# A change to a kernel

A Trainium2 kernel in raw Bass. Each change is traced through the code before it is run; then its result is given, and at the end why.

## The inputs

From the reference program:

~~~python
kernel_name = 'mk_recurrent_d2_jaxref_r8_d0f701'
~~~

The reference program's inputs, by name, type and shape:

~~~text
L0_attn_q: float32 [2, 1024, 256]
L0_attn_Wq: float32 [256, 2048]
L0_attn_bq: float32 [2048]
L0_attn_Wk: float32 [256, 128]
L0_attn_bk: float32 [128]
L0_attn_Wv: float32 [256, 128]
L0_attn_bv: float32 [128]
L0_attn_Wo: float32 [2048, 256]
L0_attn_bo: float32 [256]
L0_ffn_router_weight: float32 [64, 256]
L0_ffn_e_bias: float32 [64]
L0_ffn_w_gate: float32 [64, 256, 88]
L0_ffn_w_up: float32 [64, 256, 88]
L0_ffn_w_down: float32 [64, 88, 256]
L0_ffn_sh_gate: float32 [256, 88]
L0_ffn_sh_up: float32 [256, 88]
L0_ffn_sh_down: float32 [88, 256]
L1_attn_weight_qkv: float32 [384, 256]
L1_attn_weight_proj: float32 [256, 256]
L1_ffn_w_fc: float32 [1024, 256]
L1_ffn_w_proj: float32 [256, 1024]
~~~

## The kernel

This version passes the check below. Parts that the changes do not touch are left out, as marked.

~~~python
from contextlib import ExitStack
import concourse.bass as bass
from concourse import mybir
F32 = mybir.dt.float32
F16 = mybir.dt.float16
I32 = mybir.dt.int32
I16 = mybir.dt.int16
ACT = mybir.ActivationFunctionType
ALU = mybir.AluOpType
AX = mybir.AxisListType
P = 128
BATCH, SEQ, D = 2, 1024, 256
NTOK = BATCH * SEQ
NT = NTOK // P
KH = D // P
HQ, DH = 16, 128
NE, FF, TOPK, GROUPS, TOPG = 64, 88, 8, 8, 4
# ... lines 18 to 24 left out
FF1 = 4 * D
QB = 128.0
EPS_LN, EPS_Q = 1e-5, 1e-6
SA, SB = 8, 16
GE = 16
NG = NE // GE
HT = NT // 2
# ... lines 32 to 34 left out
XR = 8
WG = 2
# ... lines 37 to 62 stand in the diff
    return [(k // STEPS, k % STEPS) for k in range(max(done, 0), max(now, 0))]
FC = 4
# ... lines 65 to 68 left out
AHEAD = 3
WSCALE = 256.0
QKV_PARTS = ((slice(0, REP1 * HD1), WSCALE * 0.5 / HD1 ** 0.5), (slice(REP1 * HD1, GS1), WSCALE))
def build(nc, q, router, Wkv, Wo, shared, sd, wgu_d, wdn_d, wqkv, wpo, wpo4, wfc, wpj, out):
# ... lines 73 to 75 left out
    acc_d = [nc.dram_tensor(f"acc_d{i}", (NTOK + P, D), F32, kind="Internal").ap() for i in range(2)]
    tok_v = tok_d.rearrange("(t p) d -> p t d", p=P)
    acc_v = [a.rearrange("(t p) d -> p t d", p=P) for a in acc_d]
    with ExitStack() as ctx:
        def sb(name, shape, dt=F32):
            return ctx.enter_context(nc.sbuf_tensor(name, shape, dt))
        def sem(name):
            return ctx.enter_context(nc.semaphore(name))
        two = [ctx.enter_context(nc.psum_tensor(f"two{i}", [P, 1024], F32)) for i in range(4)]
        def bk_(i):
            return two[i // 2][:, (i % 2) * 512:(i % 2) * 512 + 512]
        x = sb("x", [P, NT, D])
        xr = sb("xr", [P, NT, D + NE])
        xn, s_sig = xr[:, :, 0:D], xr[:, :, D:D + NE]
# ... lines 90 to 93 left out
        wpjT = sb("wpjT", [P, FF1 // P, D], F16)
# ... lines 95 to 98 left out
        WoS = sb("WoS", [P, D])
# ... lines 100 to 109 left out
        ones16 = sb("ones16", [P, P], F16)
# ... lines 111 to 114 left out
        rstd = sb("rstd", [P, NT])
        nmr, lnt = [sb(n, [P, NT]) for n in ("nmr", "lnt")]
# ... lines 117 to 131 left out
        A = sb("A", [P, 8192])
        xT = A[:, 0:4096].rearrange("p (t k n) -> p t k n", t=NT, k=KH)
        Wo_s = A[:, 4096:8192].rearrange("p (h n) -> p h n", h=HQ)
# ... lines 135 to 139 left out
        s0 = A[:, 4096:8192].rearrange("p (t d) -> p t d", t=NT)
        F = sb("F", [P, 14848])
# ... lines 142 to 161 left out
        v_i = F[:, 13314:13826].bitcast(I16).rearrange("p (g t e) -> p g t e", g=NG, t=NT)
# ... lines 163 to 175 left out
        acc1 = F[:, 10752:14848].rearrange("p (t d) -> p t d", t=NT)
# ... lines 177 to 194 left out
        W = sb("W", [P, 8192])
# ... lines 196 to 206 left out
        tot = W[:, 0:4096].rearrange("p (t d) -> p t d", t=NT)
# ... lines 208 to 221 left out
        ld_x = [sem(f"ld_x{c}") for c in range(4)]
        ld_w0 = sem("ld_w0")
        ld_kv = sem("ld_kv")
        ld_w1 = sem("ld_w1")
        ld_wo = sem("ld_wo")
        ld_w2 = sem("ld_w2")
        ld_sh = sem("ld_sh")
        ld_e = [sem(f"ld_e{r}") for r in range(WR)]
        consts, ident_ready, zero_ready = sem("consts"), sem("ident_ready"), sem("zero_ready")
        pool_seq = sem("pool_seq")
# ... lines 232 to 239 stand in the diff
            "xT_ps", "xT_ready", "logits_ps", "tanh_ready", "bks_ready")]
        kv_ps, kv_ready, vt_ps, v_ready, gsum_ready, gw_ps, gw_ready, tern_ready, wq_hi_ready, wq_lo_ready = [sem(n) for n in (
            "kv_ps", "kv_ready", "vt_ps", "v_ready", "gsum_ready", "gw_ps", "gw_ready", "tern_ready", "wq_hi_ready", "wq_lo_ready")]
        sel_ready, pos_ps, pos_act, hot_a_ready, tid_ready, hot_ready, slot_ps, slot_l_ready, idx_ps, idxE_ready = [
            sem(n) for n in ("sel_ready", "pos_ps", "pos_act", "hot_a_ready", "tid_ready", "hot_ready", "slot_ps", "slot_l_ready",
                             "idx_ps", "idxE_ready")]
        sgu_ps, stanh_ready, shT_ready, sdn_ps, sy_ready, acc_init = [sem(n) for n in (
            "sgu_ps", "stanh_ready", "shT_ready", "sdn_ps", "sy_ready", "acc_init")]
        xg_ld = [sem(f"xg_ld{r}") for r in range(XR)]
        xgT_ps, xgT_ready, gu_ps, gtanh_ready, h_ready, hT_ps, hT_ready, y_ps, y_ready = [sem(n) for n in (
            "xgT_ps", "xgT_ready", "gu_ps", "gtanh_ready", "h_ready", "hT_ps", "hT_ready", "y_ps", "y_ready")]
        y_added = [sem(f"y_added{i}") for i in range(2)]
        acc_ld = [sem(f"acc_ld{i}") for i in range(NP)]
        sc_ps, nmax_ready, probs_ready, pT_ps, pT_act, pT_dve, o_ps, oT_ready, wo_ps, s0_ready = [sem(n) for n in (
            "sc_ps", "nmax_ready", "probs_ready", "pT_ps", "pT_act", "pT_dve", "o_ps", "oT_ready", "wo_ps", "s0_ready")]
        acc_ready, gated_ready, gate_ready, silu_ready, x1_ready, xh_ready, xT1_ps, xT_hi_ready, xT_lo_ready = [
            sem(n) for n in ("acc_ready", "gated_ready", "gate_ready", "silu_ready", "x1_ready", "xh_ready", "xT1_ps",
                             "xT_hi_ready", "xT_lo_ready")]
        scale_ready, qkv_ps, kv_ready1, own_ready, prod_ready, dif_ready, td_ready, tdv_ready, attT_ps, attT_ready, s1_ps, s1_used = [
            sem(n) for n in ("scale_ready", "qkv_ps", "kv_ready1", "own_ready", "prod_ready", "dif_ready", "td_ready",
                             "tdv_ready", "attT_ps", "attT_ready", "s1_ps", "s1_used")]
        cs_ps, wpj2_ready, wpo_ready, fc_ps, gelu_ready, sq_ready, sqsum_ready, zhalf_ready, hi_ready, lo_ready = [
            sem(n) for n in ("cs_ps", "wpj2_ready", "wpo_ready", "fc_ps", "gelu_ready", "sq_ready", "sqsum_ready",
                             "zhalf_ready", "hi_ready", "lo_ready")]
        v_in, root_ready = sem("v_in"), sem("root_ready")
        z_ps, ztanh_ready, zu_ready, out_ready, out_last, out_stored = [sem(n) for n in (
            "z_ps", "ztanh_ready", "zu_ready", "out_ready", "out_last", "out_stored")]
        def pair(a, p):
            return a.rearrange("p (s i) d -> p s i d", s=2)[:, :, p, :]
        def heads(a):
            return a.unsqueeze(2).to_broadcast([P, NKV1, REP1, HD1])
# ... lines 271 to 281 stand in the diff
            return bk_(2 + n % 3)
        def q_cols(w, cols):
            return w[:, :, :].rearrange("p k (g c) -> p (k g) c", c=GS1)[:, :, cols]
# ... lines 285 to 288 left out
        def _(sp):
            for c in range(4):
                sp.dma_start(x[:, 4 * c:4 * c + 4, :], x_v[:, 4 * c:4 * c + 4, :]).then_inc(ld_x[c], 16)
                if c == 0:
                    sp.dma_start(router_s[:, :], router).then_inc(ld_w0, 16)
            sp.dma_start(Wkv_s, Wkv).then_inc(ld_kv, 16)
            sp.dma_start(A[:, 4096:8192], Wo).then_inc(ld_wo, 16)
# ... lines 296 to 298 left out
            def load_experts(g):
                r = g % WR
                sp.dma_start(ring[r][:, 0:704], wgu_d[g]).then_inc(ld_e[r], 16)
                sp.dma_start(ring[r][0:FF, 704:1216], wdn_d[g]).then_inc(ld_e[r], 16)
# ... lines 303 to 309 stand in the diff
                    sp.dma_start(tok_d[NTOK:NTOK + P, :], xr[:, 0, :]).then_inc(xn_stored, 16)
                    sp.dma_start(shared_s[:, :], shared).then_inc(ld_sh, 16)
                    sp.dma_start(sdn, sd).then_inc(ld_sh, 16)
# ... lines 313 to 317 left out
            for g in range(WR, NE // WG):
                sp.wait_ge(y_ps, WG * (g - WR + 1))
                load_experts(g)
                if g - WR in (9, 11):
                    m = (g - WR - 9) // 2
                    if m == 0:
                        sp.wait_ge(acc_init, 2 * 16)
                        sp.wait_ge(den_ready, 1)
                    sp.dma_start((wfc_s, wpj_s)[m], (wfc, wpj)[m]).then_inc(ld_w1, 16)
                if g - WR == 13:
                    sp.wait_ge(slot_ps, NG)
# ... lines 329 to 340 stand in the diff
                for q_ in range(GT):
                    t = p + NP * q_
                    if p == LAST:
                        sp.wait_ge(out_last, q_ + 1)
                    sp.dma_start(out_v[:, t, :], x[:, t, :]).then_inc(out_stored, 16)
            sp.wait_ge(out_stored, 16 * NT)
        @block.gpsimd
        def _(pool):
            step = [0]
            def then(ins):
                step[0] += 1
                ins.then_inc(pool_seq, 1)
                pool.wait_ge(pool_seq, step[0])
# ... lines 354 to 371 left out
            def root(c):
                cols = slice(4 * c, 4 * c + 4)
                pool.wait_ge(ln1_var, c + 1)
                pool.tensor_tensor(rstd[:, cols], lnv[:, cols], expo[:, 0:4], ALU.pow).then_inc(ln1_pow, 1)
# ... lines 376 to 387 left out
            then(pool.affine_select(out=maskA[:, :], in_=ones[:, 0:SA], compare_op=ALU.is_ge, fill=0.0,
                                    base=0, pattern=[[-GE, SA]], channel_multiplier=1))
            then(pool.affine_select(out=maskA[:, :], in_=maskA[:, :], compare_op=ALU.is_ge, fill=0.0,
                                    base=GE - 1, pattern=[[GE, SA]], channel_multiplier=-1))
            then(pool.memset(nv[:, :], 1.0))
# ... lines 393 to 405 stand in the diff
                pool.indirect_dma_start(out=xg[n % XR], out_offset=None, in_=tok_d[:, :],
                                        in_offset=bass.IndirectOffsetOnAxis(ap=idxE[:, n:n + 1], axis=0))\
                    .then_inc(xg_ld[n % XR], 16)
            pool.wait_ge(idxE_ready, 1)
            pool.wait_ge(xn_stored, 3 * 16)
# ... lines 411 to 413 left out
            for n in range(NE):
                if n + XR - 1 < NE:
                    if (n + XR - 1) % GE == 0:
                        pool.wait_ge(idxE_ready, (n + XR - 1) // GE + 1)
                    gather(n + XR - 1)
                pool.wait_ge(y_ready, n + 1)
                if n >= 2:
                    pool.wait_ge(y_added[n % 2], 16 * (n // 2))
                pool.indirect_dma_start(out=acc_d[n % 2][:, :],
                                        out_offset=bass.IndirectOffsetOnAxis(ap=idxE[:, n:n + 1], axis=0),
                                        in_=ysb[n % YS], in_offset=None, compute_op=ALU.add)\
                    .then_inc(y_added[n % 2], 16)
            def total(p):
                pool.wait_ge(acc_ld[p], 32)
                then(pool.tensor_tensor(pair(tot, p), pair(tot, p), pair(acc1, p), ALU.add))
# ... lines 429 to 438 stand in the diff
                if p:
                    pool.wait_ge(attT_ps, p)
# ... lines 441 to 443 left out
            def finish(p):
                pool.wait_ge(s1_used, GT * p + GT)
                pool.tensor_tensor(pair(x, p), pair(x, p), zu, ALU.add).then_inc(out_ready, 1)
# ... lines 447 to 449 left out
                pool.tensor_tensor(ny[:, c], nv[:, c], expo[:, c], ALU.pow).then_inc(root_ready, 1)
# ... lines 451 to 457 stand in the diff
                    roots(p)
                if 0 < p + AHEAD < NP:
                    add_gated(p + AHEAD)
# ... lines 461 to 463 left out
        def _(sc):
            step = [0]
            def then(ins):
                step[0] += 1
                ins.then_inc(act, 1)
                sc.wait_ge(act, step[0])
            sc.wait_ge(ln1_var, 1)
            sc.activation(rstd[:, 0:4], lnv[:, 0:4], ACT.Sqrt).then_inc(ln1_std, 1)
            sc.wait_ge(zero_ready, 1)
            sc.activation(warm[:, :], warm[:, :], ACT.Tanh)
# ... lines 474 to 480 stand in the diff
                    .then_inc(xT_ready, 1)
            def take_tanh(h):
                sc.wait_ge(logits_ps, h + 1)
                sc.activation(s_sig[:, HT * h:HT * h + HT, :], bk_(2 + h).rearrange("p (t e) -> p t e", t=HT), ACT.Tanh,
                              scale=0.5).then_inc(tanh_ready, 1)
            def sigmoid(h):
                sc.wait_ge(sc_ready, h + 1)
                sc.activation(s_sig[:, HT * h:HT * h + HT, :], s_sig[:, HT * h:HT * h + HT, :], ACT.Copy, bias=0.5, scale=0.5)\
                    .then_inc(sig_ready, 1)
            norm(0)
# ... lines 491 to 497 stand in the diff
                if t == HT + 2:
                    sigmoid(0)
# ... lines 500 to 508 left out
            def take_v(c):
                sc.wait_ge(vt_ps, c + 1)
                sc.activation(v[:, 4 * c:4 * c + 4, :], bk_(c % 2).rearrange("p (t d) -> p t d", t=4), ACT.Copy)\
                    .then_inc(v_ready, 1)
            def number(g, t0, t1):
                sc.wait_ge(hot_a_ready, g + 1)
                for t in range(t0, t1):
# ... lines 516 to 532 stand in the diff
                sc.wait_ge(sgu_ps, c + 1)
# ... lines 534 to 536 left out
            def shared_out(c, j):
                sc.wait_ge(sdn_ps, 2 * c + j + 1)
# ... lines 539 to 550 stand in the diff
                    sc.wait_ge(pT_ps, 2 * (t - 1))
                sc.activation(probs[t % 2], two[2][:, :], ACT.Exp, bias=nmax[:, t:t + 1], scale=1.0,
                              accum_out=rsum[:, t:t + 1]).then_inc(probs_ready, 1)
            def attention_step(t, step):
                if step == 0:
                    sc.wait_ge(pT_ps, 2 * t + 1)
                    if t >= 2:
                        sc.wait_ge(o_ps, t - 1)
                    sc.activation(probT[t % 2][:, 0:4, :], bk_(0).rearrange("p (i j) -> p i j", i=4), ACT.Copy)\
                        .then_inc(pT_act, 1)
                elif step == 2 and t + 1 < NT:
                    exps(t + 1)
                elif step == 3:
                    sc.wait_ge(o_ps, t + 1)
                    if t >= 2:
                        sc.wait_ge(wo_ps, t - 1)
                    sc.activation(oT[t % 2], bk_(1)[:, 0:P], ACT.Copy).then_inc(oT_ready, 1)
            def turn(n):
# ... lines 569 to 571 left out
                sc.activation(xgT[n % 2], bk_(2)[:, 0:D].rearrange("p (k n) -> p k n", k=KH), ACT.Copy)\
                    .then_inc(xgT_ready, 1)
            def take_h(n):
                sc.wait_ge(hT_ps, n + 1)
                if n >= 2:
                    sc.wait_ge(y_ps, n - 1)
                sc.activation(hT[n % 2], hT_bank[n % 2], ACT.Copy).then_inc(hT_ready, 1)
            turn(0)
            for n in range(NE):
# ... lines 581 to 584 left out
                    sc.wait_ge(h_ready, n - 1)
# ... lines 586 to 591 stand in the diff
                    shared_gate(UP_AT[n])
                if n == START - 1:
                    exps(0)
                for step_ in beside(n):
# ... lines 596 to 599 left out
                if n == SUM_AT - 2:
                    sc.wait_ge(ld_w1, 32)
                    sc.wait_ge(slot_ps, NG)
# ... lines 603 to 606 left out
                if n == SUM_AT:
                    sc.wait_ge(gw_ps, 1)
                    sc.activation(gwv[:, :], bk_(3)[:, 0:2], ACT.Copy, scale=1.0 / (FF1 * D)).then_inc(gw_ready, 1)
                if n == WAT:
                    sc.wait_ge(ld_w2, 48)
                    for cols, scale in QKV_PARTS:
# ... lines 613 to 624 stand in the diff
                    sc.wait_ge(x1_ready, p - 2)
                for q_ in range(GT):
                    t = p + NP * q_
                    sc.activation(tg[p % 2][:, q_, :], tot[:, t, :], ACT.Tanh, scale=half_rden[:, t:t + 1]).then_inc(gate_ready, 1)
            def high_x(p):
# ... lines 630 to 633 left out
                sc.activation(xT_hi, bk_(0).rearrange("p (k n) -> p k n", k=KH), ACT.Copy).then_inc(xT_hi_ready, 1)
# ... lines 635 to 648 left out
            def high(p, j):
                if p >= 2:
                    sc.wait_ge(z_ps, p - 1)
                sc.activation(hiT[p % 2][:, 512 * j:512 * j + 512], fc_bank(FC * p + j), ACT.Copy).then_inc(hi_ready, 1)
# ... lines 653 to 697 left out
        def _(ve):
# ... lines 699 to 703 left out
            def then(ins):
                ve.wait_ge(dve, mark(ins))
            def inverse(c):
                cols = slice(4 * c, 4 * c + 4)
                y = rstd[:, cols]
                if c == 0:
                    ve.wait_ge(ln1_std, 1)
                    then(ve.reciprocal(y, y))
                else:
                    ve.wait_ge(ln1_pow, c)
# ... lines 714 to 717 left out
                ve.scalar_tensor_tensor(out=nmr[:, cols], in0=mv[:, cols, 0], scalar=-1.0, in1=y, op0=ALU.mult, op1=ALU.mult)\
                    .then_inc(rstd_ready, 1)
            for c in range(4):
# ... lines 721 to 729 left out
                ve.tensor_scalar(lnv[:, 4 * c:4 * c + 4], mv[:, 4 * c:4 * c + 4, 1], EPS_LN, None, ALU.add).then_inc(ln1_var, 1)
            ve.wait_ge(ld_w0, 16)
            ve.tensor_scalar(eb_b, eb_b, 2.0, 1.0, ALU.mult, ALU.add).then_inc(bks_ready, 1)
# ... lines 733 to 741 stand in the diff
                    ve.wait_ge(shT_ready, c)
                then(ve.scalar_tensor_tensor(out=sh_a, in0=sh_t[c % 2], scalar=1.0, in1=bk_(4)[0:FF, :], op0=ALU.add, op1=ALU.mult))
# ... lines 744 to 790 left out
            def select(g0, g1):
                es = slice(GE * g0, GE * g1)
                then(ve.tensor_scalar(sel16[:, es, :], s_rep[:, :, es].rearrange("p t e -> p e t"), BIG / 2, None, ALU.is_ge))
                ve.tensor_tensor_scan(cum16[:, es, :].rearrange("p e t -> p (e t)"), keep16[:, es, :].rearrange("p e t -> p (e t)"),
                                      sel16[:, es, :].rearrange("p e t -> p (e t)"), 0.0, ALU.mult, ALU.add).then_inc(sel_ready, 1)
# ... lines 796 to 801 stand in the diff
            def take_projected(t):
                ve.wait_ge(wo_ps, t + 1)
                u = ORDER[t]
                then(ve.scalar_tensor_tensor(out=s0[:, u, :], in0=bk_(1)[:, 0:D], scalar=rinv[:, t:t + 1], in1=bo_b,
                                             op0=ALU.mult, op1=ALU.add))
                ve.tensor_scalar(s0[:, u, :], s0[:, u, :], rden[:, u:u + 1], None, ALU.mult).then_inc(s0_ready, 1)
            def attention_step(t, step):
# ... lines 809 to 818 stand in the diff
                    ve.wait_ge(pT_ps, 2 * t + 2)
                    if t >= 2:
                        ve.wait_ge(o_ps, t - 1)
                    ve.tensor_copy(probT[t % 2][:, 4:8, :], bk_(0).rearrange("p (i j) -> p i j", i=4)).then_inc(pT_dve, 1)
                elif step == 3:
                    ve.wait_ge(probs_ready, t + 1)
                    then(ve.tensor_scalar(rsum[:, t:t + 1], rsum[:, t:t + 1], 2.0, None, ALU.mult))
                    then(ve.reciprocal(rinv[:, t:t + 1], rsum[:, t:t + 1]))
# ... lines 827 to 838 left out
            def number(g):
                ve.wait_ge(hot_a_ready, g + 1)
                for t in range(ACT_T, NT):
                    ins = ve.tensor_scalar(hot_a[:, t], hot_a[:, t], tid[:, t:t + 1], None, ALU.mult)
                ins.then_inc(hot_ready, 1)
            def later_table(g, part):
                if part == 0:
                    ve.wait_ge(pos_act, 1 if g == 1 else 2)
# ... lines 847 to 856 stand in the diff
                                      diag[:, :].unsqueeze(1).to_broadcast([P, SB, GE]), ALU.mult))
                then(ve.tensor_reduce(slotR[:, :], slot_m, AX.X, ALU.add))
                ve.tensor_tensor(slot_l, slotR[:, :].unsqueeze(1).to_broadcast([P, SA, SB]),
                                 maskA[:, :].unsqueeze(2).to_broadcast([P, SA, SB]), ALU.mult)\
                    .then_inc(slot_l_ready, 1)
            def take_indices(g):
                ve.wait_ge(idx_ps, g + 1)
                got = slot_out(g)[:, 0:GE]
                then(ve.tensor_scalar(empty[:, :], got, 0.5, trash[:, 0:1], ALU.is_lt, ALU.mult))
                ve.scalar_tensor_tensor(out=idxE[:, GE * g:GE * g + GE], in0=got, scalar=-1.0, in1=empty[:, :],
                                        op0=ALU.add, op1=ALU.add).then_inc(idxE_ready, 1)
            ve.wait_ge(pos_ps, 1)
            then(ve.tensor_copy(v_i[:, 0], pos(0).rearrange("p (e t) -> p t e", t=NT)))
            masks(0)
# ... lines 871 to 878 stand in the diff
            shared_product(0)
            def weights_sum():
# ... lines 881 to 886 left out
                ve.tensor_scalar(half_rden[:, :], rden[:, :], 0.5, None, ALU.mult).then_inc(den_ready, 1)
# ... lines 888 to 892 left out
            def put(n):
                ve.wait_ge(y_ps, n + 1)
                if n >= YS:
                    ve.wait_ge(y_added[n % 2], 16 * (n // 2 - 1))
                ve.tensor_scalar(ysb[n % YS], bk_(3)[:, 0:D], xg[n % XR][:, D + n:D + n + 1], 0.5, ALU.mult, ALU.mult)\
                    .then_inc(y_ready, 1)
# ... lines 899 to 903 left out
            def ternarise(m, c):
# ... lines 905 to 909 left out
                ins.then_inc(tern_ready, 1)
                ve.wait_ge(tern_ready, 2 * m + c + 1)
            def low_weights():
                ve.wait_ge(wq_hi_ready, 2)
                for cols, scale in QKV_PARTS:
                    ve.scalar_tensor_tensor(out=q_cols(wqT_lo, cols), in0=q_cols(wqkv_s, cols), scalar=scale,
                                            in1=q_cols(wqT_hi, cols), op0=ALU.mult, op1=ALU.subtract).then_inc(wq_lo_ready, 1)
                ve.wait_ge(ld_w2, 48)
                by_head = wpo4_s.rearrange("p (r n) -> p n r", r=REP1)
                ve.tensor_reduce(wpoS[0][0:KV1, :], by_head[0:KV1], AX.X, ALU.add).then_inc(wpo_ready, 1)
                then(ve.tensor_reduce(wpoS[1][KV1:2 * KV1, :], by_head[KV1:2 * KV1], AX.X, ALU.add))
                ve.tensor_scalar(wpoS[1][KV1:2 * KV1, :], wpoS[1][KV1:2 * KV1, :], 0.5, None, ALU.mult).then_inc(wpo_ready, 1)
            for n in range(NE):
# ... lines 923 to 930 left out
                if n in PRODUCT_AT:
# ... lines 932 to 941 stand in the diff
                    shared_weighed(4 * WEIGH_AT.index(n), 4 * WEIGH_AT.index(n) + 4)
                if n == START - 1:
                    top(0)
                for step_ in beside(n):
# ... lines 946 to 954 left out
            def centre_weights():
                ve.wait_ge(cs_ps, 1)
                ve.memset(wpj2[:, :, D:D + 1], 1.0)
                ve.scalar_tensor_tensor(out=wpj2[:, :, 0:D], in0=wpjT[:, :, :], scalar=float(FF1),
                                        in1=bk_(2)[:, 0:D].unsqueeze(1).to_broadcast([P, FF1 // P, D]), op0=ALU.mult,
                                        op1=ALU.subtract).then_inc(wpj2_ready, 1)
            def newton(p):
                c = root_cols(p)
                v, y, t_ = nv[:, c], ny[:, c], nt2[:, c]
                ve.wait_ge(root_ready, p + 3)
# ... lines 965 to 985 stand in the diff
                else:
                    ve.wait_ge(x1_first, 1)
                for q_ in range(GT):
                    last = mark(ve.bn_stats(st1[:, q_, :], x[:, p + NP * q_, :]))
# ... lines 990 to 1017 left out
            def products(p):
# ... lines 1019 to 1025 left out
                ve.scalar_tensor_tensor(out=own[p % 2][:, 1], in0=new[:, :, GS1 - HD1:GS1], scalar=scale,
                                        in1=own[p % 2][:, 0], op0=ALU.mult, op1=ALU.add).then_inc(own_ready, 1)
# ... lines 1028 to 1030 left out
            def score_difference(p):
                ve.wait_ge(prod_ready, p + 1)
                ve.tensor_reduce(dif[:, :].rearrange("p (g r) -> p g r", r=REP1), pr, AX.X, ALU.add).then_inc(dif_ready, 1)
            def low(p, j):
# ... lines 1035 to 1039 left out
                cols = slice(512 * j, 512 * j + 512)
                ve.tensor_tensor(loT[p % 2][:, cols], fc_bank(n), hiT[p % 2][:, cols], ALU.subtract).then_inc(lo_ready, 1)
            def sum_squares(p):
# ... lines 1043 to 1045 left out
                ve.tensor_reduce(sq1, sq.rearrange("p (j t b) -> p t j b", j=FC, b=2), AX.XY, ALU.add).then_inc(sqsum_ready, 1)
            def spreads(p):
# ... lines 1048 to 1052 left out
                ve.scalar_tensor_tensor(out=nv[:, 2 * GT:3 * GT], in0=st3[:, 1, :], scalar=EPS_Q, in1=msq[:, :],
                                        op0=ALU.add, op1=ALU.subtract).then_inc(v_in, 1)
# ... lines 1055 to 1059 left out
            def silu2(p):
                if p:
                    ve.wait_ge(out_ready, p)
                for q_ in range(GT):
                    ve.wait_ge(ztanh_ready, GT * p + q_ + 1)
                    ve.scalar_tensor_tensor(out=zu[:, q_, :], in0=tz[:, q_, :], scalar=1.0, in1=z_bank(q_)[:, 0:D],
                                            op0=ALU.add, op1=ALU.mult).then_inc(zu_ready, 1)
# ... lines 1067 to 1074 left out
            def close():
                for q_ in range(GT):
# ... lines 1077 to 1085 stand in the diff
                if p >= 0:
# ... lines 1087 to 1092 stand in the diff
                    low(p + 1, 0)
                if p >= -2:
# ... lines 1095 to 1099 left out
                if 0 <= p + 1 < NP:
                    products(p + 1)
                    low(p + 1, 1)
# ... lines 1103 to 1108 stand in the diff
                    first_sum()
                if 0 <= p + 1 < NP:
# ... lines 1111 to 1117 left out
        def _(pe):
            pe.wait_ge(ident_ready, 1)
            def logits(t):
                pe.wait_ge(xT_ready, t + 1)
                for k in range(KH):
                    ins = pe.matmul(bk_(2 + t // 8)[:, NE * (t % 8):NE * (t % 8) + NE], xT[:, t, k, :], rwT[:, k, :],
                                    start=(k == 0), stop=(k == KH - 1))
# ... lines 1125 to 1131 stand in the diff
                    ins = pe.transpose(bk_(t % 2)[:, P * k:P * k + P],
                                       xn[:, t, P * k:P * k + P], ident[:, :])
# ... lines 1134 to 1139 left out
            def turn_v(c):
                pe.wait_ge(kv_ready, 2 * c + 2)
                if c >= 2:
                    pe.wait_ge(v_ready, c - 1)
                for t in range(4):
                    at = P * (4 * c + t)
                    ins = pe.transpose(bk_(c % 2)[:, P * t:P * t + P], vT[:, at:at + P], ident[:, :])
                ins.then_inc(vt_ps, 1)
# ... lines 1148 to 1154 left out
            def values(c):
                if c >= 2:
                    pe.wait_ge(kv_ready, 2 * (c - 1))
                for k in range(KH):
                    ins = pe.matmul(bk_(5 + 2 * (c % 2)), Wv_s[:, k, :], xT[:, 4 * c:4 * c + 4, k, :], start=(k == 0),
                                    stop=(k == KH - 1))
                ins.then_inc(kv_ps, 1)
# ... lines 1162 to 1178 left out
            def positions(g0, g1):
                es = slice(GE * g0, GE * g1)
                out_ = bk_(0) if g1 - g0 == 2 else pos(g0)
                pe.matmul(out_, before16[:, :], sel16[:, es, :].rearrange("p e t -> p (e t)"), start=True, stop=False)
                return pe.matmul(out_, ones16[:, :], cum16[:, es, :].rearrange("p e t -> p (e t)"), start=False, stop=True)
            def slots(g):
                pe.wait_ge(hot_ready, g + 1)
                pe.wait_ge(tid_ready, ACT_T * (g + 1))
                for t in range(NT):
                    ins = pe.matmul(slot_out(g), hot_a[:, t].rearrange("p a e -> p (a e)"), hot_b[:, :, t, :],
                                    start=(t == 0), stop=(t == NT - 1))
                ins.then_inc(slot_ps, 1)
            def indices(g):
                pe.wait_ge(slot_l_ready, g + 1)
                pe.matmul(slot_out(g)[:, 0:GE], slot_l.rearrange("p a b -> p (a b)"), diag16[:, :], start=True, stop=True)\
                    .then_inc(idx_ps, 1)
# ... lines 1195 to 1197 left out
            values(0)
            keys(1)
# ... lines 1200 to 1232 stand in the diff
                    ins = pe.matmul(two[2][:, 512 * h:512 * h + 512], vT[:, rows], kT[:, at:at + 512],
                                    start=True, stop=True)
# ... lines 1235 to 1243 left out
                                       ident[:, :])
                ins.then_inc(pT_ps, 1)
# ... lines 1246 to 1262 stand in the diff
                    turn_probs(t, 1)
                elif step == 3:
                    pe.wait_ge(pT_act, t + 1)
# ... lines 1266 to 1271 stand in the diff
                    ins.then_inc(o_ps, 1)
            def turn(n):
                pe.wait_ge(xg_ld[n % XR], 16 * (n // XR + 1))
                if n:
                    pe.wait_ge(xgT_ready, n)
# ... lines 1277 to 1280 left out
            def up(n):
                pe.wait_ge(xgT_ready, n + 1)
# ... lines 1283 to 1293 left out
            def down(n):
                pe.wait_ge(hT_ready, n + 1)
                if n:
                    pe.wait_ge(y_ready, n)
                pe.matmul(bk_(3)[:, 0:D], hT[n % 2], wdn[(n // WG) % WR][:, n % WG, :], start=True, stop=True)\
                    .then_inc(y_ps, 1)
            pe.wait_ge(idxE_ready, 1)
            turn(0)
            for n in range(NE):
# ... lines 1303 to 1307 left out
                if n == SUM_AT:
                    pe.wait_ge(gsum_ready, 2)
                    pe.wait_ge(y_ready, n - 2)
                    pe.matmul(bk_(3)[:, 0:2], ones[:, :], gsum[:, :], start=True, stop=True).then_inc(gw_ps, 1)
# ... lines 1312 to 1327 stand in the diff
                    attention_step(*step_)
# ... lines 1329 to 1340 stand in the diff
                    pe.wait_ge(xT_lo_ready, p)
                for q_ in range(GT):
# ... lines 1343 to 1386 left out
            def down1(p, j):
# ... lines 1388 to 1391 left out
                for q_ in range(GT):
                    for c in (2 * j, 2 * j + 1):
                        at = PW * c + P * q_
                        for part in (hiT, loT):
                            pe.matmul(z_bank(q_)[:, 0:D + 1], part[p % 2][:, at:at + P], wpj2[:, c, 0:D + 1],
                                      start=(c == 0 and part is hiT), stop=(c == FF1 // P - 1 and part is loT))
            def square_sums(p):
                pe.wait_ge(sqsum_ready, p + 1)
# ... lines 1400 to 1407 stand in the diff
            pe.wait_ge(wpj2_ready, 1)
            for p in range(-1, NP):
                if p + 1 < NP:
# ... lines 1411 to 1464 left out
~~~

## The check

Each version is built for the chip and then run in the instruction-level simulator with its race detector on. The run must end, and the outputs must be finite and agree with the reference within bounds. A version can fail by a data race, a semaphore race, a deadlock, NaN or inf, wrong values, a read of memory that it has not written, or a refusal by the build. The simulator fills memory that was never written with NaN and refuses most reads of bytes that still belong to an earlier tile.

## Change 1, to the kernel above

~~~diff
--- before.py
+++ after.py
@@ -37,26 +37,24 @@
 WR = 5
 YS = 4
 STEPS = 4
-BESIDE = NT * STEPS
-START = 9
+START = 19
+LATE = 2
+BESIDE = (NT - LATE) * STEPS
 ACT_T = 10
-LN_ACT = 12
 SUM_AT, TERN_AT = 34, (38, 44, 50, 56)
 ZW0 = 544
 SC = 4
-DOWN_AT = {1: (0, 0), 2: (0, 1), 3: (1, 0), 4: (1, 1), 5: (2, 0), 6: (2, 1), 7: (3, 0), 8: (3, 1)}
-UP_AT = {1: 1, 3: 2, 5: 3}
-PRODUCT_AT = {2: 1, 4: 2, 6: 3}
-HOT_AT = {0: (1, 0), 1: (1, 1), 2: (1, 2), 3: (1, 3), 9: (2, 0), 10: (2, 1), 11: (2, 2), 13: (2, 3),
-          19: (3, 0), 20: (3, 1), 21: (3, 2), 23: (3, 3)}
-NUMBER_AT = {1: (1, 0), 2: (1, 1), 10: (2, 0), 11: (2, 1), 20: (3, 0), 21: (3, 1)}
-SLOTS_AT, SPREAD_AT, TURN_AT, TAKE_AT = 4, 5, 6, 7
-SLOTS_TILE = {2: 2, 5: 3}
-TURN_TILE = {3: 2, 6: 3}
-DEN_AT, WEIGH_AT = 8, (12, 14, 16, 18)
+DOWN_AT = {1: (0, 0), 2: (0, 1), 6: (1, 0), 7: (1, 1), 11: (2, 0), 12: (2, 1), 16: (3, 0), 17: (3, 1)}
+UP_AT = {3: 1, 8: 2, 13: 3}
+PRODUCT_AT = {4: 1, 9: 2, 14: 3}
+POS_AT = 1
+HOT_AT = {2: (1, 0), 3: (1, 1), 4: (1, 2), 7: (2, 0), 8: (2, 1), 9: (2, 2), 12: (3, 0), 13: (3, 1), 14: (3, 2)}
+NUMBER_AT = {2: (1, 0), 3: (1, 1), 7: (2, 0), 8: (2, 1), 12: (3, 0), 13: (3, 1)}
+SLOTS_AT, SPREAD_AT, TURN_AT, TAKE_AT = {5: 1, 10: 2, 15: 3}, {6: 1, 11: 2, 16: 3}, {7: 1, 12: 2, 17: 3}, {8: 1, 13: 2, 18: 3}
+DEN_AT, WEIGH_AT = 10, (18, 20, 22, 24)
 NP = NT // 2
 GT = 2
-WAT = 57
+WAT = 41
 ORDER = [p + NP * i for p in range(NP) for i in range(2)]
 def beside(n):
     done, now = (n - START) * BESIDE // (NE - START), (n + 1 - START) * BESIDE // (NE - START)
@@ -232,8 +230,8 @@
         wos_done = sem("wos_done")
         dve = sem("dve_seq")
         act = sem("act_seq")
-        ln1_var, ln1_std, ln1_pow, rstd_ready, xn_act, xn_dve, xn_stored, den_ready = [sem(n) for n in (
-            "ln1_var", "ln1_std", "ln1_pow", "rstd_ready", "xn_act", "xn_dve", "xn_stored", "den_ready")]
+        ln1_var, ln1_std, ln1_pow, rstd_ready, xn_ready, xn_stored, den_ready = [sem(n) for n in (
+            "ln1_var", "ln1_std", "ln1_pow", "rstd_ready", "xn_ready", "xn_stored", "den_ready")]
         sc_ready, sig_ready = sem("sc_ready"), sem("sig_ready")
         tot_first, silu_first, x1_first = sem("tot_first"), sem("silu_first"), sem("x1_first")
         xT_ps, xT_ready, logits_ps, tanh_ready, bks_ready = [sem(n) for n in (
@@ -271,11 +269,7 @@
         def pos(g):
             return bk_((2, 1, 0, 0)[g])[:, 256 * (g == 3):256 * (g == 3) + 256]
         def slot_out(g):
-            return bk_((6, 1, 4, 4)[g])[:, 0:SB * GE]
-        def xn_wait(eng, n):
-            eng.wait_ge(xn_act, min(n, LN_ACT))
-            if n > LN_ACT:
-                eng.wait_ge(xn_dve, n - LN_ACT)
+            return bk_((6, 1, 1, 1)[g])[:, 0:SB * GE]
         def z_bank(q):
             return bk_(5 + 2 * q)
         def fc_bank(n):
@@ -303,7 +297,7 @@
             sp.wait_ge(zero_ready, 1)
             clear(0)
             for h in range(2):
-                xn_wait(sp, HT * h + HT)
+                sp.wait_ge(xn_ready, HT * h + HT)
                 sp.wait_ge(sig_ready, h + 1)
                 sp.dma_start(tok_v[:, HT * h:HT * h + HT, :], xr[:, HT * h:HT * h + HT, :]).then_inc(xn_stored, 16)
                 if h == 0:
@@ -329,12 +323,19 @@
                     sp.dma_start(wqkv_s.rearrange("p k n -> p (k n)"), wqkv).then_inc(ld_w2, 16)
                     sp.dma_start(wpoT[:, :, :].rearrange("p k n -> p (k n)"), wpo).then_inc(ld_w2, 16)
                     sp.dma_start(wpo4_s, wpo4).then_inc(ld_w2, 16)
-            for i in range(2):
-                sp.wait_ge(y_added[i], 16 * (NE // 2))
-            for p in range(NP):
-                for a, dst in zip(acc_v, (tot, acc1)):
-                    sp.dma_start(pair(dst, p), a[:, 0:NT, :].rearrange("p (s i) d -> p s i d", s=2)[:, :, p, :])\
-                        .then_inc(acc_ld[p], 16)
+            def load_acc(i, p):
+                sp.dma_start(pair((tot, acc1)[i], p), acc_v[i][:, 0:NT, :].rearrange("p (s i) d -> p s i d", s=2)[:, :, p, :])\
+                    .then_inc(acc_ld[p], 16)
+            sp.wait_ge(y_ps, NE)
+            sp.wait_ge(y_added[0], 16 * (NE // 2))
+            load_acc(0, 0)
+            load_acc(0, 1)
+            sp.wait_ge(y_added[1], 16 * (NE // 2))
+            load_acc(1, 0)
+            load_acc(1, 1)
+            for p in range(2, NP):
+                load_acc(0, p)
+                load_acc(1, p)
             for p in range(NP):
                 if p < LAST:
                     sp.wait_ge(out_ready, p + 1)
@@ -393,13 +394,6 @@
             then(pool.memset(wpoS[0][KV1:2 * KV1, :], 0.0))
             then(pool.memset(wpoS[1][0:KV1, :], 0.0))
             pool.memset(gsum[:, :], 0.0).then_inc(consts, 1)
-            pool.wait_ge(ld_wo, 16)
-            then(pool.tensor_tensor(WoS[:, :], Wo_s[:, 0, :], Wo_s[:, 1, :], ALU.add))
-            for h in range(2, HQ):
-                ins = pool.tensor_tensor(WoS[:, :], WoS[:, :], Wo_s[:, h, :], ALU.add)
-                if h < HQ - 1:
-                    then(ins)
-            ins.then_inc(wos_done, 1)
             def gather(n):
                 if n >= XR:
                     pool.wait_ge(y_ready, n - XR + 1)
@@ -429,10 +423,13 @@
                 pool.tensor_tensor(pair(tot, p), pair(tot, p), pair(xn, p), ALU.add).then_inc(acc_ready, 1)
             def gated(p):
                 pool.wait_ge(s0_ready, 2 * p + 2)
-                pool.wait_ge(acc_ready, p)
+                pool.wait_ge(acc_ready, p - 1)
                 pool.tensor_tensor(pair(s0, p), pair(s0, p), pair(tot, p), ALU.mult).then_inc(gated_ready, 1)
             def add_gated(p):
-                pool.wait_ge(silu_ready, p)
+                if p == 1:
+                    pool.wait_ge(silu_first, 2)
+                else:
+                    pool.wait_ge(silu_ready, p - 1)
                 pool.tensor_tensor(pair(x, p), pair(x, p), tg[p % 2], ALU.add).then_inc(x1_ready, 1)
             def weigh(p):
                 pool.wait_ge(td_ready, p + 1)
@@ -451,7 +448,7 @@
             for p in range(-AHEAD, NP):
                 if p >= 0:
                     weigh(p)
-                if 0 < p + AHEAD < NP:
+                if 1 < p + AHEAD < NP:
                     total(p + AHEAD)
                     gated(p + AHEAD)
                 if p >= -2:
@@ -474,7 +471,7 @@
             def norm(t):
                 sc.wait_ge(rstd_ready, t // 4 + 1)
                 sc.activation(xn[:, t, :], x[:, t, :], ACT.Identity, bias=nmr[:, t:t + 1], scale=rstd[:, t:t + 1])\
-                    .then_inc(xn_act, 1)
+                    .then_inc(xn_ready, 1)
             def take_xT(t):
                 sc.wait_ge(xT_ps, t + 1)
                 sc.activation(xT[:, t, :, :], bk_(t % 2)[:, 0:D].rearrange("p (k n) -> p k n", k=KH), ACT.Copy)\
@@ -491,7 +488,7 @@
             norm(1)
             for t in range(NT):
                 take_xT(t)
-                if t + 2 < LN_ACT:
+                if t + 2 < NT:
                     norm(t + 2)
                 if t == HT:
                     take_tanh(0)
@@ -516,17 +513,18 @@
                     sc.activation(hot_a[:, t], hot_a[:, t], ACT.Copy, scale=tid[:, t:t + 1]).then_inc(tid_ready, 1)
             sc.wait_ge(bks_ready, 1)
             take_k(0)
+            sigmoid(1)
             take_vT(0)
-            sigmoid(1)
             take_k(1)
             take_vT(1)
             take_v(0)
             take_k(2)
             take_vT(2)
             take_v(1)
-            number(0, 0, ACT_T)
             take_k(3)
+            number(0, 0, ACT_T // 2)
             take_vT(3)
+            number(0, ACT_T // 2, ACT_T)
             take_v(2)
             take_v(3)
             def shared_gate(c):
@@ -539,12 +537,13 @@
                 t = SC * c + 2 * j
                 sc.activation(xn[:, t:t + 2, :], bk_(0).rearrange("p (t d) -> p t d", t=2), ACT.Copy, scale=0.5)\
                     .then_inc(sy_ready, 1)
-            sc.wait_ge(wos_done, 1)
+            sc.wait_ge(wos_done, 4)
             shared_gate(0)
-            sc.wait_ge(pos_ps, 2)
-            sc.activation(v_i[:, 1], pos(1).rearrange("p (e t) -> p t e", t=NT), ACT.Copy).then_inc(pos_act, 1)
-            sc.activation(v_i[:, 2:4], bk_(0).rearrange("p (g e t) -> p g t e", g=2, t=NT), ACT.Copy).then_inc(pos_act, 1)
             sc.wait_ge(xn_stored, 3 * 16)
+            def take_positions():
+                sc.wait_ge(pos_ps, 2)
+                sc.activation(v_i[:, 1], pos(1).rearrange("p (e t) -> p t e", t=NT), ACT.Copy).then_inc(pos_act, 1)
+                sc.activation(v_i[:, 2:4], bk_(0).rearrange("p (g e t) -> p g t e", g=2, t=NT), ACT.Copy).then_inc(pos_act, 1)
             def exps(t):
                 sc.wait_ge(nmax_ready, t + 1)
                 if t >= 2:
@@ -586,6 +585,8 @@
                 sc.activation(eth[n % 2], gu[n % 2][:, 0:FF], ACT.Tanh, scale=0.5).then_inc(gtanh_ready, 1)
                 if n:
                     take_h(n - 1)
+                if n == POS_AT:
+                    take_positions()
                 if n in DOWN_AT:
                     shared_out(*DOWN_AT[n])
                 if n in UP_AT:
@@ -613,12 +614,15 @@
                         sc.activation(q_cols(wqT_hi, cols), q_cols(wqkv_s, cols), ACT.Copy, scale=scale).then_inc(wq_hi_ready, 1)
                     sc.activation(wpoT[:, :, :], wpoT[:, :, :], ACT.Copy, scale=0.5).then_inc(wpo_ready, 1)
             take_h(NE - 1)
+            for t in range(NT - LATE, NT):
+                for step_ in range(STEPS):
+                    attention_step(t, step_)
             sc.activation(warm[:, :], warm[:, :], ACT.Gelu)
             def gate(p):
-                if p:
-                    sc.wait_ge(acc_ready, p)
+                if p >= 2:
+                    sc.wait_ge(acc_ready, p - 1)
                 else:
-                    sc.wait_ge(tot_first, 1)
+                    sc.wait_ge(tot_first, p + 1)
                 if p == 2:
                     sc.wait_ge(x1_first, 1)
                 elif p > 2:
@@ -733,9 +737,6 @@
             ve.wait_ge(ld_kv, 16)
             ve.tensor_scalar(bks[:, :], bkc, 1.0 / DH, None, ALU.mult).then_inc(bks_ready, 1)
             inverse(3)
-            ve.wait_ge(rstd_ready, 4)
-            for t in range(LN_ACT, NT):
-                ve.tensor_scalar(xn[:, t, :], x[:, t, :], rstd[:, t:t + 1], nmr[:, t:t + 1], ALU.mult, ALU.add).then_inc(xn_dve, 1)
             def shared_product(c):
                 ve.wait_ge(stanh_ready, c + 1)
                 if c:
@@ -796,6 +797,11 @@
             route(0)
             route(1)
             select(0, 1)
+            def head_sum(i):
+                if i == 0:
+                    ve.wait_ge(ld_wo, 16)
+                cols = slice(D // 4 * i, D // 4 * i + D // 4)
+                ve.tensor_reduce(WoS[:, cols], Wo_s.rearrange("p h n -> p n h")[:, cols, :], AX.X, ALU.add).then_inc(wos_done, 1)
             def top(t):
                 ve.wait_ge(sc_ps, t + 1)
                 ve.tensor_reduce(nmax[:, t:t + 1], two[2][:, :], AX.X, ALU.max, negate=True).then_inc(nmax_ready, 1)
@@ -809,10 +815,6 @@
                 if step == 0:
                     if t:
                         take_projected(t - 1)
-                    if t in SLOTS_TILE:
-                        spread_slots(SLOTS_TILE[t])
-                    if t in TURN_TILE:
-                        take_indices(TURN_TILE[t])
                 elif step == 1 and t + 1 < NT:
                     top(t + 1)
                 elif step == 2:
@@ -847,10 +849,10 @@
                     ve.wait_ge(slot_ps, g)
                     masks(g)
                     hot_high(g)
-                elif part < 3:
+                else:
                     hot_low(SB // 2 * (part - 1), SB // 2 * part)
-                else:
-                    number(g)
+                    if part == 2:
+                        number(g)
             def spread_slots(g):
                 ve.wait_ge(slot_ps, g + 1)
                 then(ve.tensor_tensor(slot_m, slot_out(g).rearrange("p (b e) -> p b e", e=GE),
@@ -871,8 +873,12 @@
             hot_high(0)
             hot_low(0, SB)
             number(0)
+            head_sum(0)
+            head_sum(1)
             spread_slots(0)
             take_indices(0)
+            head_sum(2)
+            head_sum(3)
             select(1, NG)
             ve.wait_ge(ld_sh, 2 * 16)
             ve.tensor_scalar(bo_b, bo_b, 0.5, None, ALU.mult)
@@ -932,10 +938,10 @@
                     shared_product(PRODUCT_AT[n])
                 if n in HOT_AT:
                     later_table(*HOT_AT[n])
-                if n == SPREAD_AT:
-                    spread_slots(1)
-                if n == TAKE_AT:
-                    take_indices(1)
+                if n in SPREAD_AT:
+                    spread_slots(SPREAD_AT[n])
+                if n in TAKE_AT:
+                    take_indices(TAKE_AT[n])
                 if n == DEN_AT:
                     weights_sum()
                 if n in WEIGH_AT:
@@ -965,21 +971,22 @@
                 then(ve.tensor_tensor(t_, y, y, ALU.mult))
                 then(ve.scalar_tensor_tensor(out=t_, in0=t_, scalar=-0.5, in1=v, op0=ALU.mult, op1=ALU.mult))
                 then(ve.scalar_tensor_tensor(out=y, in0=t_, scalar=1.5, in1=y, op0=ALU.add, op1=ALU.mult))
-            def first_total():
-                ve.wait_ge(acc_ld[0], 32)
-                then(ve.tensor_tensor(pair(tot, 0), pair(tot, 0), pair(acc1, 0), ALU.add))
-                ve.tensor_tensor(pair(tot, 0), pair(tot, 0), pair(xn, 0), ALU.add).then_inc(tot_first, 1)
-                ve.wait_ge(tot_first, 1)
-                then(ve.tensor_tensor(pair(s0, 0), pair(s0, 0), pair(tot, 0), ALU.mult))
+            def first_total(p):
+                ve.wait_ge(acc_ld[p], 32)
+                then(ve.tensor_tensor(pair(tot, p), pair(tot, p), pair(acc1, p), ALU.add))
+                ve.tensor_tensor(pair(tot, p), pair(tot, p), pair(xn, p), ALU.add).then_inc(tot_first, 1)
+            def first_gated(p):
+                ve.wait_ge(tot_first, p + 1)
+                then(ve.tensor_tensor(pair(s0, p), pair(s0, p), pair(tot, p), ALU.mult))
             def first_sum():
                 ve.wait_ge(silu_first, 1)
                 ve.tensor_tensor(pair(x, 0), pair(x, 0), tg[0], ALU.add).then_inc(x1_first, 1)
             def silu(p):
                 ve.wait_ge(gate_ready, GT * p + GT)
-                if p:
-                    ve.wait_ge(gated_ready, p)
+                if p >= 2:
+                    ve.wait_ge(gated_ready, p - 1)
                 ve.scalar_tensor_tensor(out=tg[p % 2], in0=tg[p % 2], scalar=1.0, in1=pair(s0, p), op0=ALU.add, op1=ALU.mult)\
-                    .then_inc(silu_ready if p else silu_first, 1)
+                    .then_inc(silu_ready if p >= 2 else silu_first, 1)
             def moments(p):
                 if p:
                     ve.wait_ge(x1_ready, p)
@@ -1077,9 +1084,13 @@
                     ve.wait_ge(s1_used, GT * LAST + q_ + 1)
                     ve.tensor_tensor(x[:, LAST + NP * q_, :], x[:, LAST + NP * q_, :], zu[:, q_, :], ALU.add)\
                         .then_inc(out_last, 1)
+            centre_weights()
+            for t in range(NT - LATE, NT):
+                for step_ in range(STEPS):
+                    attention_step(t, step_)
             take_projected(NT - 1)
-            centre_weights()
-            first_total()
+            first_total(0)
+            first_gated(0)
             for p in range(-AHEAD, NP):
                 if 0 <= p + 1 < NP:
                     low_x(p + 1)
@@ -1087,6 +1098,8 @@
                     sum_squares(p)
                 if 0 <= p + 2 < NP:
                     moments(p + 2)
+                if p == -2:
+                    first_total(1)
                 if p >= 0:
                     spreads(p)
                 if 0 <= p + 1 < NP:
@@ -1103,6 +1116,8 @@
                     score_difference(p + 1)
                 if p >= 0:
                     silu2(p)
+                if p + AHEAD == 1:
+                    first_gated(1)
                 if p + AHEAD < NP:
                     silu(p + AHEAD)
                 if p + AHEAD == 0:
@@ -1125,7 +1140,7 @@
                 if t % 8 == 7:
                     ins.then_inc(logits_ps, 1)
             for t in range(NT):
-                xn_wait(pe, t + 1)
+                pe.wait_ge(xn_ready, t + 1)
                 if t >= 2:
                     pe.wait_ge(xT_ready, t - 1)
                 for k in range(KH):
@@ -1200,33 +1215,30 @@
             values(1)
             turn_v(0)
             keys(2)
+            values(2)
+            turn_v(1)
             pe.wait_ge(sel_ready, 1)
             pe.wait_ge(tanh_ready, 2)
             positions(0, 1).then_inc(pos_ps, 1)
-            values(2)
-            turn_v(1)
             keys(3)
             values(3)
             turn_v(2)
+            turn_v(3)
             pe.wait_ge(kv_ready, 8)
             slots(0)
             indices(0)
-            turn_v(3)
             pe.wait_ge(ld_sh, 2 * 16)
             shared_up(0)
-            pe.wait_ge(sel_ready, 2)
-            pe.wait_ge(v_ready, 4)
-            positions(1, 2)
-            positions(2, 4).then_inc(pos_ps, 1)
+            def later_positions():
+                pe.wait_ge(sel_ready, 2)
+                pe.wait_ge(v_ready, 4)
+                positions(1, 2)
+                positions(2, 4).then_inc(pos_ps, 1)
             def score(t):
                 if t:
                     pe.wait_ge(probs_ready, t)
                 else:
                     pe.wait_ge(shT_ready, NT // SC)
-                if t - 1 in SLOTS_TILE:
-                    pe.wait_ge(slot_l_ready, SLOTS_TILE[t - 1] + 1)
-                if t - 1 in TURN_TILE:
-                    pe.wait_ge(idxE_ready, TURN_TILE[t - 1] + 1)
                 for h in range(2):
                     at = (ORDER[t] // NP) * SEQ + 512 * h
                     rows = slice(P * ORDER[t], P * ORDER[t] + P)
@@ -1246,17 +1258,13 @@
             def project0(t):
                 pe.wait_ge(oT_ready, t + 1)
                 if t == 0:
-                    pe.wait_ge(wos_done, 1)
+                    pe.wait_ge(wos_done, 4)
                 pe.matmul(bk_(1)[:, 0:D], oT[t % 2], WoS[:, :], start=True, stop=True).then_inc(wo_ps, 1)
             def attention_step(t, step):
                 if step == 0:
                     turn_probs(t, 0)
                     if t:
                         project0(t - 1)
-                    if t in SLOTS_TILE:
-                        slots(SLOTS_TILE[t])
-                    if t in TURN_TILE:
-                        indices(TURN_TILE[t])
                 elif step == 1 and t + 1 < NT:
                     score(t + 1)
                 elif step == 2:
@@ -1266,6 +1274,8 @@
                     pe.wait_ge(pT_dve, t + 1)
                     if t:
                         pe.wait_ge(s0_ready, t)
+                    else:
+                        pe.wait_ge(idxE_ready, NG)
                     for i in range(8):
                         ins = pe.matmul(bk_(1)[:, 0:P], v[:, (ORDER[t] // NP) * NP + i, :], probT[t % 2][:, i, :], start=(i == 0),
                                         stop=(i == 7))
@@ -1312,16 +1322,17 @@
                     pe.wait_ge(gw_ready, 1)
                 if n >= 2:
                     down(n - 2)
+                if n == POS_AT:
+                    later_positions()
+                    pe.wait_ge(pos_act, 2)
                 if n in DOWN_AT:
-                    if n == 1:
-                        pe.wait_ge(pos_act, 2)
                     shared_down(*DOWN_AT[n])
                 if n in UP_AT:
                     shared_up(UP_AT[n])
-                if n == SLOTS_AT:
-                    slots(1)
-                if n == TURN_AT:
-                    indices(1)
+                if n in SLOTS_AT:
+                    slots(SLOTS_AT[n])
+                if n in TURN_AT:
+                    indices(TURN_AT[n])
                 if n == START - 1:
                     score(0)
                 for step_ in beside(n):
@@ -1329,12 +1340,15 @@
             turn_h(NE - 1)
             for n in range(NE - 2, NE):
                 down(n)
-            pe.wait_ge(y_ready, NE)
+            pe.wait_ge(tern_ready, 4)
+            pe.wait_ge(xgT_ready, NE)
+            for c in range(FF1 // P):
+                ins = pe.matmul(bk_(2)[:, 0:D], ones16[:, :], wpjT[:, c, :], start=(c == 0), stop=(c == FF1 // P - 1))
+            ins.then_inc(cs_ps, 1)
+            for t in range(NT - LATE, NT):
+                for step_ in range(STEPS):
+                    attention_step(t, step_)
             project0(NT - 1)
-            def column_sums():
-                for c in range(FF1 // P):
-                    ins = pe.matmul(bk_(2)[:, 0:D], ones16[:, :], wpjT[:, c, :], start=(c == 0), stop=(c == FF1 // P - 1))
-                ins.then_inc(cs_ps, 1)
             def turn_x(p):
                 pe.wait_ge(xh_ready, GT * p + GT)
                 if p:
@@ -1400,8 +1414,6 @@
                 for q_ in range(GT):
                     ins = pe.matmul(z_bank(q_)[:, D + 1:D + 2], sq1[:, P * q_:P * q_ + P], ones[:, 0:1], start=True, stop=True)
                 ins.then_inc(z_ps, 1)
-            pe.wait_ge(tern_ready, 4)
-            column_sums()
             pe.wait_ge(wq_hi_ready, 2)
             pe.wait_ge(wq_lo_ready, 2)
             pe.wait_ge(s0_ready, NT)
~~~

### Trace

1. Hunks in order.
- Constants: `START` 19, `BESIDE` 56, new schedule tables, `WAT` 41.
- `xn_act` and `xn_dve` merge into `xn_ready`; ScalarE normalises all 16 tiles.
- `slot_out` for groups 2 and 3 moves from bank 4 to bank 1.
- SP: loads into `tot` and `acc1` are reordered behind `y_ps` and `y_added`.
- Pool: the `WoS` sum goes with its `ld_wo` wait; pair 1 leaves `total` and `gated`; counts shift by one.
- ScalarE: prologue reordered, `wos_done` 4, `take_positions` at n=1, late tiles 14 and 15.
- VectorE: `head_sum`, table steps, `first_total(p)`, `first_gated(p)`, earlier `centre_weights`.
- TensorE: `later_positions`, an `idxE_ready` wait, column sums in bank 2 moved up, `y_ready` 64 wait removed.

2. `xn_ready`. `norm(0)`, `norm(1)` and `norm(t + 2)` for t=0..13 give 16 increments, all from ScalarE. SP waits for 8 and 16, TensorE for t+1. `norm(12)` needs `rstd_ready` 4 from `inverse(3)`, which VectorE issues before `route(0)`, so no cycle runs through `sigmoid(0)`.

3. `head_sum`. The input is [128, 64, 16] fp32 from SBUF, reduced along X into 64 disjoint columns of `WoS`: legal on VectorE. `head_sum(0)` carries the `ld_wo` wait. Four increments match both `wos_done` waits. `Wo_s` shares `A[:, 4096:8192]` with `s0`. The first `s0` write follows `wo_ps` 1, and `project0(0)` waits for `wos_done` 4. The overlap is ordered.

4. Prologue cycle? `positions(0, 1)` follows `turn_v(1)` and needs `sel_ready` 1, which depends on no later TensorE work. ScalarE `number(0, 0, 5)` needs `hot_a_ready` 1, downstream of `pos_ps` 1. `take_vT(3)` then follows and lifts `kv_ready` to 8 for `turn_v(3)`, which also needs `v_ready` 2 from the earlier `take_v(1)`. `slots(0)` needs `tid_ready` 10, given by the second `number` call. `wos_done` 4 follows `take_indices(0)`, whose inputs all precede ScalarE's wait. Every wait is reachable.

5. n=1. `later_positions` writes banks 1 and 0 after `v_ready` 4 frees both. TensorE then blocks on `pos_act` 2 until ScalarE passes `take_h(0)` in its own trip 1. Can `hT_ps` 1 arrive by then? `turn_h(NE - 1)` stands after the loop, so trip n turns n−1. Between `later_positions` and the loop's end only printed calls remain, so `turn_h(0)` lies earlier in trip 1 (lines 1303 to 1307 are left out). `shared_down(0, 0)` rewrites bank 0 after `pos_act` 2.

6. Bank 1 chain.
- `slots(1)` at n=5 follows TensorE's `pos_act` 2 wait, so `pos(1)` has been read.
- `spread_slots(1)` at 6 waits `slot_ps` 2, `indices(1)` at 7 waits `slot_l_ready` 2, `take_indices(1)` at 8 waits `idx_ps` 2.
- Does `slots(2)` at 10 overwrite what `take_indices(1)` reads? It waits `hot_ready` 3, raised by `number(2)` at VectorE trip 9, after trip 8. The Trainium skill, "PSUM — Partial Sum Buffer", gives VectorE's queue as strict FIFO, and `then` waits in `spread_slots`-style code drain it between steps.
- Group 3: take(2) at 13, `hot_ready` 4 at 14, `slots(3)` at 15, take(3) at 18.
- The first attention write to bank 1 is step (0,3), k=3, at n=22, since 4·56//45 = 4. The new `pe.wait_ge(idxE_ready, NG)` covers it.

7. Table buffers. Part 0 for groups 2 and 3 runs at n=7 and 12 and waits `slot_ps` 2 and 3, raised at 5 and 10. ScalarE `number` now shares trip 2 with VectorE part 0 and waits `hot_a_ready` 2; `gtanh_ready` 3 is raised earlier in that ScalarE trip. Pool needs `idxE_ready` 2, 3, 4 at n=9, 25, 41, supplied at trips 8, 13, 18.

8. Banks 4 and 0. `shared_product(3)` at 14 precedes `score(0)` at 18 through `shT_ready` 4. `shared_out(3, 1)` reads bank 0 at n=17. ScalarE's `exps(0)` at 18 comes after it, and `turn_probs(0, 0)` at n=19 transposes those probabilities; its wait line is left out.

9. `SUM_AT` 34. TensorE blocks on `gw_ready` before its own `beside(34)`, while ScalarE runs `beside(34)` first. Does that lock? 15·56//45 = 18 and 16·56//45 = 19, so k=18 is step (4,2), `exps(5)`. It waits `nmax_ready` 6 and `pT_ps` 8. `score(5)` and `top(5)` are k=17 at n=33, and `pT_ps` 8 came at k=14. Neither needs TensorE's trip 34, so the step proceeds.

10. `WAT` 41. `ld_w2` 48 is issued at g−5=13 after `y_ps` 28 and `slot_ps` 4, both well before trip 41. The declarations of `wqT_hi` and `wqT_lo` are left out.

11. Tail. `beside(63)` ends at k=55, step (13,3). All three engines then run tiles 14 and 15 with unchanged step waits. The column sums write bank 2 after `xgT_ready` 64, its last ScalarE reader, and after `tern_ready` 4. `centre_weights` waits `cs_ps` 1, issued before TensorE's late steps. The removed `y_ready` 64 wait guarded bank 3. `pe.wait_ge(s0_ready, NT)` now covers it, as `take_projected(15)` is VectorE's after the expert work. Bank 2 is reused after `wpj2_ready` 1.

12. Accumulator loads. `acc_d[0]` is read after `y_added[0]` 512 and `acc_d[1]` after `y_added[1]` 512. `y_ps` 64 shows every `down` has finished. Each `acc_ld[p]` gets two DMAs and is waited at 32. These loads and the `wpj2` write now overlap late attention. Whether `tot`, `acc1` or `wpj2` share bytes with `kT`, `v`, `probs` or `oT` is decided in lines left out. The same holds for `sel16` and `cum16` against the expert buffers at n=0 and 1.

13. Shifted counts.
- `tot_first`: 1 from `first_total(0)`, 2 from `first_total(1)` at p=−2; `gate(0)` and `gate(1)` wait 1 and 2.
- `acc_ready` and `gated_ready`: pair 2 gives 1 and pair 7 gives 6; the waits are p−1.
- `silu_first`: `first_sum` waits 1 before `silu(1)` is issued; `add_gated(1)` waits 2.
- `silu_ready`: pair 7 gives 6 and is waited as 6.
- `x1_ready` still counts from pair 1.
- Pool at p=−2 runs `roots(-2)` before `add_gated(1)`, so `newton(-2)` is fed before `silu(1)`. At p=−1, `moments(1)` finds `x1_ready` 1.
The counts agree.

14. Weighing. No printed line shows an unordered access, a wrong count or a cycle. The riskiest new printed access is the reuse of bank 1 by `slots(2)` and `slots(3)`, closed by `pe.wait_ge(hot_ready, g + 1)`, and for attention by `pe.wait_ge(idxE_ready, NG)`. The remaining risk is a data race through aliases in omitted declarations (steps 10 and 12). The forecast is a pass.

Verdict before the run: it passes the check (chance of passing: 69 in 100).

### Result

The version passed the check. It also gave the right result on a Trainium2 chip.

## Why change 1 passed

A near version failed with a data race:

~~~text
RaceCondition: Single-core race (core 0)
WRITE(W) without proper synchronization with prior op READ(W) which is PE instruction #854, but this WRITE is only synchronized with PE instructions through #853. The current op is SDMA packets on HWDGE queue of SP (qSPDynamicHW) engines 0,1,2,3,4,5,6,7,8,9,10,11,12,13,14,15 (#83 on engine 0).
Prior Instruction I-5729 :  PE Matmult wait:S[y_ready]>=63 out=[dt.float32@two1_set+512:[[1024, 128], [1, 256]]] in=[dt.float32@W_set+2176:[[8192, 88], [1, 256]], dt.float32@W_set+6528:[[8192, 88], [1, 128]]] start_tensor_calc=True stop_tensor_calc=True tile_size=(128, 128) tile_position=(0, 0)  update:S[y_ps]++1
[cut]
~~~

From that version to this one:

~~~diff
--- before.py
+++ after.py
@@ -327,4 +327,5 @@
                 sp.dma_start(pair((tot, acc1)[i], p), acc_v[i][:, 0:NT, :].rearrange("p (s i) d -> p s i d", s=2)[:, :, p, :])\
                     .then_inc(acc_ld[p], 16)
+            sp.wait_ge(y_ps, NE)
             sp.wait_ge(y_added[0], 16 * (NE // 2))
             load_acc(0, 0)
~~~

The most exposed place is the split of the accumulator loads. `load_acc(0, 0)` writes `tot`, which is `W[:, 0:4096]`. Of the two `y_added` counters it now waits only for `y_added[0]`, no longer for both. Even experts 0 to 62 raise `y_added[0]`, so 16·32 = 512 follows `y_ready` 63 and thus `down(62)`, but says nothing of `down(63)`.

The near version's message names that pair. The prior read is a TensorE matmul waiting on `y_ready>=63` and raising `y_ps`, which is `down(63)`. One operand is at `W_set+2176`, [88, 256], the 256-column `wdn` operand of `down`, covering 2176:2432 and so inside 0:4096. The write is an SP HWDGE DMA, a load of `tot` issued before the `y_added[1]` wait (`load_acc(0, 0)` writes 2048:2304 and `load_acc(0, 1)` writes 2304:2560), ordered only through PE instruction #853 while the reader is #854.

`sp.wait_ge(y_ps, NE)` closes it: the 64th increment rides on that matmul. The rule, from the Trainium skill page "PSUM — Partial Sum Buffer", is that an increment attached to an engine instruction fires at its completion. In the original kernel, the wait on `y_added[1]` at 512 covered `down(63)` through `y_ready` 64. The near version's behaviour on a chip is not run.

The trace in hindsight. Step 12 decided it: "`y_ps` 64 shows every `down` has finished" is the wait whose absence raced. The step did not say which bytes it guards. The message shows a `down` operand inside `tot`'s range of `W`, a layout in left-out lines. Steps 5, 8, 10 and 12 rested on left-out lines, and step 6 leaned on VectorE's FIFO order. The simulator pass settles the alias doubts of steps 10 and 12 for the check; the chip run gave the right result.

To carry over. When a DMA into a shared SBUF region is moved to start after only one of two parity-split completion counters, check which last reader the dropped counter used to cover. Confirm that a wait which covers that reader, such as one on its own semaphore, now orders the write.
